# A change to a kernel

A Trainium2 kernel in raw Bass. Each change is traced through the code before it is run; then its result is given, and at the end why.

## The inputs

The reference program's inputs, by name, type and shape:

~~~text
L0_attn_x: float32 [8, 512, 128]
L0_attn_w_qkv: float32 [384, 128]
L0_attn_w_proj: float32 [128, 128]
L0_attn_b_proj: float32 [128]
L0_ffn_gamma: float32 [128]
L0_ffn_beta: float32 [128]
L0_ffn_Wg: float32 [8, 128]
L0_ffn_W1: float32 [8, 128, 512]
L0_ffn_b1: float32 [8, 512]
L0_ffn_W2: float32 [8, 512, 128]
L0_ffn_b2: float32 [8, 128]
L0_c: float32 [8, 128]
L0_wmod: float32 [128, 768]
L1_attn_Wq: float32 [128, 128]
L1_attn_bq: float32 [128]
L1_attn_Wk: float32 [128, 128]
L1_attn_bk: float32 [128]
L1_attn_Wv: float32 [128, 1024]
L1_attn_bv: float32 [1024]
L1_attn_gamma: float32 [128]
L1_attn_beta: float32 [128]
L1_ffn_gate_w: float32 [8, 128]
L1_ffn_expert_w: float32 [8, 128, 128]
L1_c: float32 [8, 128]
L1_wmod: float32 [128, 768]
~~~

## The kernel

This version passes the check below. Parts that the changes do not touch are left out, as marked.

~~~python
import concourse.bass as bass
from concourse import mybir
from contextlib import ExitStack
f32 = mybir.dt.float32
bf16 = mybir.dt.bfloat16
ALU = mybir.AluOpType
ACT = mybir.ActivationFunctionType
AX = mybir.AxisListType
P = 128
B, S, D = 8, 512, 128
PAIRS = B // 2
NT = 2 * S // P
# ... lines 13 to 15 left out
E = 8
F = 512
FC = F // P
H0, DH0 = 16, 8
H1, DH1 = 8, 16
KX = DH0 * H0 + H0
# ... lines 22 to 28 stand in the diff
    def loop(self, i, stage):
        self.base += self.n
        self.i, self.stage, self.per, self.n = i, stage, STEPS[stage], 0
    def end(self, turns):
        assert self.n == self.per, (self.stage, self.n, "steps in a turn, not", self.per)
        self.base, self.i, self.n = self.base + turns * self.per, None, 0
    def count(self, ins):
        ins.then_inc(self.sem, 1)
        self.n += 1
    def wait(self, back=0):
        if self.i is None:
            self.eng.wait_ge(self.sem, self.base + self.n - back)
        else:
            self.eng.wait_ge(self.sem, self.i * self.per + (self.base + self.n - back))
    def link(self, ins):
        self.count(ins)
        self.wait()
def build(nc, io, out):
    ctx = ExitStack()
    with ctx:
        ctx.enter_context(nc.allow_non_contiguous_dma(reason="small weights, laid out by columns once"))
        def sb(name, shape, dt=f32):
            return ctx.enter_context(nc.sbuf_tensor(name, shape, dt))
        def sem(name):
            return ctx.enter_context(nc.semaphore(name))
        X = sb("X", [P, PAIRS * NT, D])
        modb = sb("modb", [P, 2, PAIRS, 6, D])
        gbias = sb("gbias", [P, PAIRS, D])
        identf = sb("identf", [P, P])
# ... lines 58 to 63 left out
        expT = sb("expT", [P, E, D])
        wgT = sb("wgT", [P, E])
# ... lines 66 to 75 stand in the diff
        gam1 = sb("gam1", [P, 1])
        bet1 = sb("bet1", [P, 1])
        wqkv1 = sb("wqkv1", [P, 3, D])
        bqkv1 = sb("bqkv1", [P, 3, D])
        Hb = sb("Hb", [P, NT, D])
        Zb = sb("Zb", [P, NT, D])
        xT = sb("xT", [P, NT * P])
        st = sb("st", [P, NT, 6])
        mom = sb("mom", [P, NT, 2])
# ... lines 85 to 88 left out
        rstd = sb("rstd", [P, NT])
        A1 = sb("A1", [P, 16384])
        A2 = sb("A2", [P, 6144])
        PS = ctx.enter_context(nc.psum_tensor("PS", [P, 8, 512], f32))
        PSf = PS[:, :, :].rearrange("p b n -> p (b n)")
# ... lines 94 to 100 stand in the diff
        a2 = A2[:, :]
        wv_raw = a1[:, 0:8 * D].rearrange("p (o j) -> p o j", j=8)
        bv_raw = a1[:, 8 * D:16 * D].rearrange("p (o j) -> p o j", j=8)
        wmod = a1[:, 16 * D:28 * D].rearrange("p (l n) -> p l n", l=2)
# ... lines 105 to 107 left out
        def modrow(blk, pair, j):
            return modb[:, blk, pair, j, :].unsqueeze(1).broadcast_to([P, NT, D])
        def tiles(buf, pair):
            return buf[:, bass.ds(pair * NT, NT), :]
        s_silu, s_mod, s_modc, s_wT, s_wTc, s_wx = (sem(n) for n in (
            "silu_exp", "mod_in_psum", "mod_copied", "weights_transposed", "weights_copied", "weights_in_place"))
# ... lines 114 to 122 stand in the diff
                                    "qk", "v", "term1", "rest", "terms", "scores", "maxsplit", "maxT", "scoresT",
                                    "probs", "pv", "out", "outT", "x"))
        c_free = [sem(f"c_banks{k}_free") for k in range(2)]
        t_out = [sem(f"c_terms_out{k}") for k in range(2)]
        s_in = [sem(f"c_stacks_in{k}") for k in range(2)]
        m_in = [sem(f"c_max_in{k}") for k in range(2)]
        k_in = sem("c_pattern_in")
        split = [nc.dram_tensor(f"split{k}", [2, 3, P, S], bf16, kind="Internal").ap() for k in range(2)]
        d_h, d_tr, d_hT, d_lg, d_mm, d_sel, d_x, d_out = (
            sem("d_" + n) for n in ("h", "tr", "hT", "logits", "expert", "selected", "x", "out"))
        def stats_and_normalise(v, own, src, dst, turn, done=None):
            for t in range(NT):
                last = nc.vector.bn_stats(st[:, t, :], src(t))
            last.then_inc(stats_ready, 1)
            v.wait_ge(rstd_ready, turn)
            for t in range(NT):
                last = nc.vector.tensor_scalar(dst[:, t, :], src(t), mom[:, t, 0:1], rstd[:, t:t + 1],
                                               ALU.subtract, ALU.mult)
            if done is None:
                own.link(last)
            else:
                last.then_inc(done, 1)
        def moments(p, own, turn):
            tt = nc.gpsimd.tensor_tensor
            p.wait_ge(stats_ready, turn)
            own.count(tt(mom[:, :, :], st[:, :, 1:3], st[:, :, 4:6], ALU.add))
            own.link(tt(dm[:, :], st[:, :, 1], st[:, :, 4], ALU.subtract))
            own.count(tt(mom[:, :, :], mom[:, :, :], scales[:, :, :], ALU.mult))
            own.link(tt(dm[:, :], dm[:, :], half[:, :], ALU.mult))
            own.link(tt(dm[:, :], dm[:, :], dm[:, :], ALU.mult))
            own.link(tt(dm[:, :], dm[:, :], mom[:, :, 1], ALU.add))
            own.link(tt(dm[:, :], dm[:, :], epst[:, :], ALU.add))
            tt(rstd[:, :], dm[:, :], mhalf[:, :], ALU.pow).then_inc(rstd_ready, 1)
        NORMS = {"A": 1, "B": 2, "C": 2, "D": 1}
        NB = {"A": 0}
# ... lines 158 to 172 left out
        oa, o = take(a1, 2 * S, o)
        oaT, o = take(a1, 2 * S, o)
        k_e, k_r, phik, oa = (x.rearrange("p (b c d) -> p b c d", b=2, c=NC) for x in (k_e, k_r, phik, oa))
        vx = vx.rearrange("p (b c d) -> p b c d", b=2, c=NC)
# ... lines 177 to 201 stand in the diff
        kst = [w2f[:, 2048:4096].bitcast(bf16).rearrange("p (h n) -> p h n", h=H1), kst12[:, 0], kst12[:, 1]]
        terms = [m0f.bitcast(bf16)[:, 3072 * k:3072 * (k + 1)].rearrange("p (t j n) -> p t j n", t=2, j=3)
                 for k in range(2)]
        rest = w1f[:, 0:1024].rearrange("p (t n) -> p t n", t=2)
# ... lines 206 to 211 stand in the diff
        mT = sb("mT", [12, 2, S], bf16)
# ... lines 213 to 216 left out
        dm2 = sb("dm2", [P, 1])
# ... lines 218 to 223 stand in the diff
            if k < HEADS:
                ITEMS.append(("s1", k // H1, k % H1))
            if 0 <= k - LAG < HEADS:
                ITEMS.append(("s2", (k - LAG) // H1, (k - LAG) % H1))
# ... lines 228 to 433 left out
        def stage_c_tensor(pe):
# ... lines 435 to 437 left out
            for at, (kind, b, h, n, u) in enumerate(schedule()):
# ... lines 439 to 505 left out
                if kind == "fin":
                    pe.wait_ge(c_ot, 4 * (b + 1))
                    for g in range(2):
                        ps = take(g)
# ... lines 510 to 513 left out
        def transpose_tiles(pe, src, done):
            for t in range(NT):
                last = nc.tensor.transpose(bank(t // 4)[:, P * (t % 4):P * (t % 4) + P], src[:, t, :], identf[:, :])
                if t % 4 == 3:
                    last.then_inc(done, 1)
        @block.sync
        def _(eng):
            eng.dma_start(cT[:, 0, :], io["L0_c"].rearrange("b d -> d b")).then_inc(ld["c"], 16)
            eng.dma_start(cT[:, 1, :], io["L1_c"].rearrange("b d -> d b")).then_inc(ld["c"], 16)
            eng.dma_start(wmod[:, 0, :], io["L0_wmod"]).then_inc(ld["mod"], 16)
            eng.dma_start(wmod[:, 1, :], io["L1_wmod"]).then_inc(ld["mod"], 16)
            for b in range(B):
                eng.dma_start(X[QL * (b % 2):QL * (b % 2 + 1), NT * (b // 2):NT * (b // 2 + 1), :],
                              io["L0_attn_x"][b].rearrange("(h q) d -> q h d", q=QL)).then_inc(ld["x"], 16)
# ... lines 528 to 538 stand in the diff
                for bb in range(2):
                    eng.dma_start(out[2 * pair + bb].rearrange("(h q) d -> q h d", q=QL),
                                  X[QL * bb:QL * (bb + 1), NT * pair:NT * (pair + 1), :]).then_inc(d_out, 16)
            eng.wait_ge(d_out, 16 * B)
        @block.gpsimd
        def _(p):
            own = Own(p, own_p)
            nc.gpsimd.memset(identf[:, :], 0.0).then_inc(own_p, 1)
# ... lines 547 to 558 left out
            for m in (identf, identb):
                own.count(nc.gpsimd.affine_select(out=m[:, :], in_=m[:, :], compare_op=ALU.not_equal, fill=1.0,
                                                  base=0, pattern=[[-1, P]], channel_multiplier=1))
            own.count(nc.gpsimd.tensor_copy(prio[:, :], cwide[:, 0, 0, 0:E].bitcast(mybir.dt.int32)))
            for c0, cols in ((0, [[-DH0, H0], [0, DH0]]), (D, [[-DH0, H0]])):
                part = blockmask[:, c0:c0 + (D if c0 == 0 else H0)]
                own.wait()
                own.count(nc.gpsimd.affine_select(out=part, in_=part, compare_op=ALU.is_ge, fill=0.0, base=0,
                                                  pattern=cols, channel_multiplier=1))
                own.wait()
                own.count(nc.gpsimd.affine_select(out=part, in_=part, compare_op=ALU.is_ge, fill=0.0, base=DH0 - 1,
# ... lines 570 to 575 stand in the diff
                                                  fill=-1.0, base=-4 * i, pattern=[[-1, 4], [0, S]],
                                                  channel_multiplier=1))
            own.wait()
            nc.gpsimd.memset(rstd[:, :], 0.0).then_inc(consts, 1)
# ... lines 580 to 585 stand in the diff
                with p.Fori(0, PAIRS) as i:
                    own.loop(i, "P" + stage)
                    for j in range(k):
                        moments(p, own, i * k + (NB[stage] + j + 1))
                own.end(PAIRS)
        @block.scalar
        def _(a):
            a.dma_start(wqkv_raw, io["L0_attn_w_qkv"].rearrange("(t p) d -> p t d", p=P)).then_inc(ld["w0"], 16)
            a.dma_start(wproj_raw, io["L0_attn_w_proj"]).then_inc(ld["w0"], 16)
            a.dma_start(exp_raw, io["L1_ffn_expert_w"].rearrange("e f h -> f e h")).then_inc(ld["w0"], 16)
            a.dma_start(bproj[:, :], io["L0_attn_b_proj"].unsqueeze(0).broadcast_to([P, D])).then_inc(ld["bc"], 16)
# ... lines 597 to 613 left out
            with a.Fori(0, PAIRS) as i:
# ... lines 615 to 623 left out
                for bb in range(2):
                    a.wait_ge(a_kv, i * 2 + (bb + 1))
                    kv = bank(4 + 2 * bb, 2).rearrange("p (c n) -> p c n", c=NC)
                    nc.scalar.activation(k_e[:, bb], kv[:, :, 0:D], ACT.Exp)
                    nc.scalar.activation(k_r[:, bb], kv[:, :, 0:D], ACT.Relu)
                    nc.scalar.copy(vx[:, bb, :, 0:D], kv[:, :, D:2 * D]).then_inc(a_act, 1)
                for bb in range(2):
# ... lines 631 to 658 stand in the diff
                    a.wait_ge(d_tr, i * 2 + (j + 1))
                    nc.scalar.copy(xT[:, 512 * j:512 * j + 512], bank(j)).then_inc(d_hT, 1)
        @block.vector
        def _(v):
# ... lines 663 to 667 left out
            v.wait_ge(consts, 1)
# ... lines 669 to 701 left out
            for i in range(PAIRS):
# ... lines 703 to 731 left out
                nc.vector.tensor_tensor(Zb[:, :, :], bank(2, 2).rearrange("p (t d) -> p t d", t=NT),
# ... lines 733 to 802 stand in the diff
                own.loop(i, "D")
                xt = tiles(X, i)
                g = gw
                stats_and_normalise(v, own, lambda t: X[:, i * NT + t, :], Zb, i + (NB["D"] + 1))
                own.link(nc.vector.tensor_tensor(Zb[:, :, :], Zb[:, :, :], modrow(1, i, 4), ALU.mult))
                nc.vector.tensor_tensor(Hb[:, :, :], Zb[:, :, :], modrow(1, i, 3), ALU.add).then_inc(d_h, 1)
                v.wait_ge(d_h, i + 1)
                v.wait_ge(d_lg, i + 1)
                lg = bank(2)[:, 0:NT * E].rearrange("p (t e) -> p t e", t=NT)
# ... lines 812 to 814 left out
                own.link(nc.vector.tensor_reduce(g["m1"], g["w"], axis=AX.X, op=ALU.max))
                own.link(nc.vector.tensor_tensor(g["oh1"], g["w"], over_experts(g["m1"]), ALU.is_equal))
# ... lines 817 to 833 left out
        def _(pe):
# ... lines 835 to 855 left out
            for i in range(PAIRS):
# ... lines 857 to 889 left out
                for t in range(NT):
                    last = nc.tensor.matmul(bank(2 + t // 4)[:, D * (t % 4):D * (t % 4) + D], oaT[:, P * t:P * t + P], wprojT,
# ... lines 892 to 953 stand in the diff
                transpose_tiles(pe, Hb, d_tr)
# ... lines 955 to 976 left out
    arrays, io = {}, {}
# ... lines 978 to 980 left out
        io[name] = nc.dram_tensor(f"in_{name}_dram", a.shape, _mybir.dt.from_np(a.dtype), kind="ExternalInput").ap()
# ... lines 982 to 985 left out
~~~

## The check

Each version is built for the chip and then run in the instruction-level simulator with its race detector on. The run must end, and the outputs must be finite and agree with the reference within bounds. A version can fail by a data race, a semaphore race, a deadlock, NaN or inf, wrong values, a read of memory that it has not written, or a refusal by the build. The simulator fills memory that was never written with NaN and refuses most reads of bytes that still belong to an earlier tile. The race detector takes semaphore waits and drains, with what follows from them, as order. Queue order serves between TensorE's matmuls and transposes, except in the row-tile case below; on another engine it does not order a compute instruction's write after an earlier compute instruction's read, whatever the distance. It also counts as data races, when nothing orders them, two engines on one PSUM bank and 32-partition quadrant, reads included; two matmuls from different row tiles of one tiling mode into one bank and quadrant; and two Pool instructions in which different Q7 cores both read or both write the same 16 partitions, the cores being counted from each operand's start partition. A wait on an engine's compute instruction covers its earlier compute instructions. Most reads of SBUF or PSUM bytes last written under another tensor's name are refused, padding included.

## Change 1, to the kernel above

~~~diff
--- before.py
+++ after.py
@@ -22,7 +22,11 @@
 KS = 6 * DH1
 KM = KS + 12
 LAG = 6
-STEPS = {"D": 72, "PA": 7, "PB": 14, "PD": 7}
+TILES = 2 * NT + E - 1
+TG = (TILES + 3) // 4
+WR = 4
+WROW = F + FC * D + FC
+STEPS = {"D": 72, "PA": 7, "PD": 7}
 class Own:
     def __init__(self, eng, sem):
         self.eng, self.sem, self.base, self.n, self.i, self.per = eng, sem, 0, 0, None, 0
@@ -66,10 +70,7 @@
         gateT = sb("gateT", [P, E])
         cT = sb("cT", [P, 2, B])
         cs = sb("cs", [P, 2, B])
-        W1 = sb("W1", [P, E, F])
-        W2 = sb("W2", [P, E, FC, D])
-        b1c = sb("b1c", [P, E, FC])
-        b2r = sb("b2r", [E, D])
+        wbuf = sb("wbuf", [P, 8192])
         bproj = sb("bproj", [P, D])
         gam0 = sb("gam0", [P, 1])
         bet0 = sb("bet0", [P, 1])
@@ -94,7 +95,7 @@
         def bank(b, n=1):
             return PSf[:, 512 * b:512 * (b + n)]
         own_v, own_p, own_a = sem("own_v"), sem("own_p"), sem("own_a")
-        ld = {k: sem("ld_" + k) for k in ("c", "mod", "x", "w0", "wg", "moe", "w1", "v", "bc", "d")}
+        ld = {k: sem("ld_" + k) for k in ("c", "mod", "x", "w0", "wg", "w1", "v", "bc", "d", "wd")}
         consts = sem("consts")
         stats_ready, rstd_ready = sem("stats_ready"), sem("rstd_ready")
         a1 = A1[:, :]
@@ -114,9 +115,16 @@
         a_h, a_tr, a_hT, a_q, a_kv, a_act, a_phi, a_kvx, a_kvb, a_num, a_o, a_oT, a_oTs, a_pr, a_ga = (
             sem("a_" + n) for n in ("h", "tr", "hT", "q", "kv", "act", "phi", "kvx", "kvb", "num", "o", "oT", "oTs",
                                     "proj", "gated"))
-        b_z, b_tr, b_xT, b_lg, b_l, b_e, b_g, b_gT, b_gTs, b_b2, b_mm, b_ge, b_y, b_ac, b_ac0 = (
-            sem("b_" + n) for n in ("z", "tr", "xT", "logits", "shifted", "exp", "gates", "gT", "gTs",
-                                    "b2", "hidden", "gelu", "y", "acc", "acc_begun"))
+        (b_n2, b_h, b_z, b_tr, b_lg, b_l, b_mask, b_rank, b_et, b_pos, b_xt, b_xe, b_mm, b_ge, b_y, b_ye, b_cb,
+         ga_in, zx) = (
+            sem("b_" + n) for n in ("first_norm", "modulated", "z", "tr", "logits", "shifted", "mask", "ranks",
+                                    "tile_experts", "slots", "slots_turned", "slots_scaled", "hidden", "gelu", "y", "y_read",
+                                    "combined", "gathered", "slots_zeroed"))
+        b_free = [sem(f"b_banks{k}_free") for k in range(2)]
+        sc_out = [sem(f"b_scattered{k}") for k in range(2)]
+        ys_out = [sem(f"b_y_stored{k}") for k in range(2)]
+        x_in = [sem(f"b_slots_in{k}") for k in range(3)]
+        w_in = [sem(f"b_weights_in{k}") for k in range(4)]
         (c_ready, c_n2, c_h, c_z, c_tr, c_bq, c_bqs, c_wq, c_qk, c_v, c_t1, c_rest, c_T, c_s1, c_mx, c_mt, c_s2, c_p,
          c_pv, c_ot, c_fT, c_x) = (
             sem("c_" + n) for n in ("ready", "first_norm", "modulated", "z", "tr", "bias_turned", "bias", "wq_in_place",
@@ -177,25 +185,49 @@
         kvb = kvb.rearrange("p (b n) -> p b n", b=2)
         rden = rden.rearrange("p (b c h) -> p b c h", b=2, c=NC)
         xTb = xT[:, :].rearrange("p (b n) -> p b n", b=2)
-        hid = a1[:, 0:2 * FC * 512].rearrange("p (r f n) -> p r f n", r=2, f=FC)
-        acc = a1[:, 4096:4096 + NT * D].rearrange("p (t d) -> p t d", t=NT)
-        gb_ = 4096 + NT * D
+        hs = a1[:, 0:1024].rearrange("p (r f n) -> p r f n", r=2, f=FC)
+        xq = a1[:, 1024:2048].rearrange("p (r n) -> p r n", r=2)
+        ys = a1[:, 2048:3072].rearrange("p (r t d) -> p r t d", r=2, d=D)
+        xg = a1[:, 3072:3072 + 24 * D].rearrange("p (t d) -> p t d", d=D)
+        yt = a1[:, 6144:8192].rearrange("p (k t d) -> p k t d", k=2, d=D)
+        gb_ = 9728
         gw = {}
-        for k in ("l", "p", "w", "oh1", "oh2", "p2", "g"):
+        for k in ("l", "p", "w", "oh1", "oh2", "p2"):
             gw[k] = a1[:, gb_:gb_ + NT * E].rearrange("p (t e) -> p t e", t=NT)
             gb_ += NT * E
-        for k in ("m", "s", "t1", "t2", "m1", "den", "rd", "c1", "c2"):
+        for k in ("m", "s", "t1", "t2", "m1", "den", "rd"):
             gw[k] = a1[:, gb_:gb_ + NT]
             gb_ += NT
-        gates = [gw["g"], a1[:, 13312:13312 + NT * E].rearrange("p (t e) -> p t e", t=NT)]
-        xTs = [xT[:, :], a1[:, 12288:12288 + NT * P]]
-        gTs = a1[0:E, gb_:gb_ + NT * P]
+        def small(n, *shape):
+            nonlocal gb_
+            gb_ += n
+            names = "abc"[:len(shape)]
+            x = a1[:, gb_ - n:gb_]
+            return x.rearrange("p (%s) -> p %s" % (" ".join(names), " ".join(names)), **dict(zip(names, shape))) \
+                if len(shape) > 1 else x
+        mask = small((NT + 1) * E, NT + 1, E)
+        cc = small(4 * NT, 2, 2, NT)
+        sq, pm = small(E * E, E, E), small(NT * E, NT, E)
+        tl, st8, en = small(E), small(E), small(E)
+        ex, ef = small(TILES * (E - 1), TILES, E - 1), small(TILES)
+        posf = small(2 * NT, 2, NT)
+        posi = [small(2 * NT, 2, NT).bitcast(mybir.dt.int32) for _ in range(2)]
+        et = [small(TILES).bitcast(mybir.dt.int32) for _ in range(2)]
+        hb = [Hb[:, :, :], small(NT * D, NT, D)]
+        z2 = [small(NT * D, NT, D) for _ in range(2)]
+        wst = wbuf[:, 0:WR * WROW].rearrange("p (r n) -> p r n", r=WR)
+        upper, ones = small(P), small(P)
+        before, thr = small(E * E, E, E), small(24)
+        b2s = small(WR * D, WR, D)
+        assert gb_ <= 16384
+        wd = nc.dram_tensor("experts_by_row", [E, P, WROW], f32, kind="Internal").ap()
+        xs = [nc.dram_tensor(f"slots_in{k}", [TILES * P, D], f32, kind="Internal").ap() for k in range(2)]
+        yd = [nc.dram_tensor(f"slots_out{k}", [TILES * P, D], f32, kind="Internal").ap() for k in range(2)]
         probs = a1.rearrange("p (r h c n) -> p r h c n", r=2, h=4, c=NC)
         def over_experts(x):
             return x.unsqueeze(2).broadcast_to([P, NT, E])
         prio_b = prio[:, :].unsqueeze(1).broadcast_to([P, NT, E])
-        w1f = W1[:, :, :].rearrange("p e f -> p (e f)")
-        w2f = W2[:, :, :, :].rearrange("p e c d -> p (e c d)")
+        w1f, w2f = wbuf[:, 0:4096], wbuf[:, 4096:8192]
         m0f = modb[:, 0].rearrange("p r j d -> p (r j d)")
         kst12 = sb("kst12", [P, 2, H1, S], bf16)
         qst = [a2.bitcast(bf16)[:, H1 * S * k:H1 * S * (k + 1)].rearrange("p (h n) -> p h n", h=H1) for k in range(3)]
@@ -206,6 +238,7 @@
         vv = w1f[:, 1024:4096].rearrange("p (b c h k) -> p b c h k", b=3, c=NC, h=H1)
         OT = w2f[:, 0:2048].rearrange("p (g r b q) -> p g r b q", g=2, r=8, b=2)
         Fb = wa[:, :, :]
+        zero = kst12[:, 1, 0, 0:2 * D].bitcast(f32)
         mxs = sb("mxs", [P, 2, NC, 4])
         mxr = sb("mxr", [P, NC, 4])
         mxt = sb("mxt", [P, 2, NC, 12], bf16)
@@ -218,6 +251,292 @@
         rd1 = bqkv1[:, 0, 0:64].rearrange("p (g r h) -> p g r h", g=2, r=8)
         def psb(b):
             return bank(b).bitcast(bf16)
+        ITEMS_B = []
+        def route(i, kinds):
+            ITEMS_B.extend((kind, i, 0) for kind in kinds)
+        route(0, ("n1", "n2", "n3", "n4", "tr", "lg", "rank", "sc", "xl"))
+        ITEMS_B.append(("xt", 0, 0))
+        AT = {1: ("n1",), 4: ("n2",), 7: ("n3",), 9: ("n4",), 11: ("tr",), 13: ("lg",), 16: ("rank",), 18: ("sc",),
+              20: ("xl",)}
+        for i in range(PAIRS + 1):
+            for T in range(TILES):
+                if i < PAIRS:
+                    ITEMS_B.append(("e", i, T))
+                    if T % 4 == 2 and T // 4 + 1 < TG:
+                        ITEMS_B.append(("xt", i, T // 4 + 1))
+                    if i + 1 < PAIRS and T == TILES - 1:
+                        ITEMS_B.append(("xt", i + 1, 0))
+                if i and T == 2:
+                    ITEMS_B.append(("ga", i - 1, 0))
+                if i and T == 6:
+                    ITEMS_B.append(("cb", i - 1, 0))
+                if i + 1 < PAIRS:
+                    route(i + 1, AT.get(T, ()))
+        TURN_B = {"n1": 1, "n2": 1, "n3": 2, "n4": 2}
+        RING_B = ("tr", "lg", "rank")
+        use_b, u = {}, 0
+        for item in ITEMS_B:
+            use_b[item] = u
+            u += item[0] in RING_B
+        def pair_b(u):
+            return bank(2 * (u % 2), 2)
+        def b_emptied(eng, kind, i):
+            u = use_b[kind, i, 0]
+            eng.wait_ge(b_free[u % 2], u // 2 + 1)
+        def group_end(T):
+            return T % 4 == 3 or T == TILES - 1
+        def stage_b_sync(eng):
+            regs = {}
+            def weights(n):
+                i, T = divmod(n, TILES)
+                if T == 0:
+                    eng.wait_ge(b_et, i + 1)
+                if n >= WR:
+                    eng.wait_ge(b_y, n - WR + 1)
+                e = eng.value_load(et[i % 2][0:1, T:T + 1], min_val=0, max_val=E - 1)
+                eng.dma_start(wst[:, n % WR, :], wd[bass.ds(e, 1)].rearrange("e p n -> p (e n)")).then_inc(w_in[n % WR], 16)
+                eng.dma_start(b2s[0:1, n % WR, :], io["L0_ffn_b2"][bass.ds(e, 1)]).then_inc(w_in[n % WR], 16)
+            eng.wait_ge(ld["wd"], 16 * (1 + FC + FC))
+            for kind, i, T in ITEMS_B:
+                n, q = TILES * i + T, TG * i + T // 4
+                if kind == "xl":
+                    if i == 0:
+                        for k in range(WR - 1):
+                            weights(k)
+                    eng.wait_ge(sc_out[i % 2], 256 * (i // 2 + 1))
+                    for j in range(3):
+                        lo, hi = 8 * j, min(8 * j + 8, TILES)
+                        if i:
+                            eng.wait_ge(b_xt, TG * (i - 1) + 2 * j + 2)
+                        eng.dma_start(xg[:, lo:hi, :], xs[i % 2][P * lo:P * hi].rearrange("(t p) d -> p t d", p=P))\
+                            .then_inc(x_in[j], 16)
+                if kind == "e":
+                    if n + WR - 1 < TILES * PAIRS:
+                        weights(n + WR - 1)
+                    if T >= 2 and group_end(T - 2) or T == TILES - 1:
+                        for k in [T - 2] * group_end(T - 2) + [T] * (T == TILES - 1):
+                            q = TG * i + k // 4
+                            lo, hi = P * (k // 4 * 4), P * (k + 1)
+                            eng.wait_ge(b_ye, q + 1)
+                            eng.dma_start(yd[i % 2][lo:hi].rearrange("(t p) d -> p t d", p=P),
+                                          ys[:, q % 2, 0:(hi - lo) // P, :]).then_inc(ys_out[q % 2], 16)
+        def stage_b_gpsimd(p, own):
+            turn = NB["B"]
+            for kind, i, T in ITEMS_B:
+                if kind == "n1" or kind == "n3":
+                    moments(p, own, NB["B"] + 2 * i + TURN_B[kind])
+                if kind == "n2":
+                    p.wait_ge(b_n2, i + 1)
+                    own.link(nc.gpsimd.tensor_tensor(Zb[:, :, :], Zb[:, :, :], modrow(0, i, 4), ALU.mult))
+                    nc.gpsimd.tensor_tensor(hb[i % 2], Zb[:, :, :], modrow(0, i, 3), ALU.add).then_inc(b_h, 1)
+                if kind == "sc":
+                    p.wait_ge(b_pos, i + 1)
+                    p.wait_ge(b_z, i + 1)
+                    if i == 0:
+                        p.wait_ge(zx, 32)
+                    for k in range(2):
+                        for t in range(NT):
+                            nc.gpsimd.indirect_dma_start(
+                                xs[i % 2], bass.IndirectOffsetOnAxis(ap=posi[i % 2][:, k, t:t + 1], axis=0),
+                                z2[i % 2][:, t, :], None).then_inc(sc_out[i % 2], 16)
+                if kind == "ga":
+                    for k in range(2):
+                        p.wait_ge(ys_out[k], 16 * 3 * (i + 1))
+                    if i:
+                        p.wait_ge(b_cb, i)
+                    for k in range(2):
+                        for t in range(NT):
+                            nc.gpsimd.indirect_dma_start(
+                                yt[:, k, t, :], None, yd[i % 2],
+                                bass.IndirectOffsetOnAxis(ap=posi[i % 2][:, k, t:t + 1], axis=0)).then_inc(ga_in, 16)
+        def stage_b_scalar(a):
+            for kind, i, T in ITEMS_B:
+                n, q, u = TILES * i + T, TG * i + T // 4, use_b[kind, i, T]
+                if kind == "tr":
+                    a.wait_ge(b_tr, i + 1)
+                    for j in range(2):
+                        last = nc.scalar.activation(xT[:, 512 * j:512 * j + 512], pair_b(u)[:, 512 * j:512 * j + 512],
+                                                    ACT.Identity, bias=bet0[:, :], scale=gam0[:, :])
+                    last.then_inc(b_free[u % 2], 1)
+                if kind == "lg":
+                    a.wait_ge(b_l, i + 1)
+                    nc.scalar.activation(gw["p"], gw["l"], ACT.Exp).then_inc(b_free[u % 2], 1)
+                if kind == "xt":
+                    q = TG * i + T
+                    w = P * min(4, TILES - 4 * T)
+                    a.wait_ge(b_xt, q + 1)
+                    if q >= 2:
+                        a.wait_ge(b_mm, TILES * ((q - 2) // TG) + min(4 * ((q - 2) % TG) + 4, TILES))
+                    nc.scalar.activation(xq[:, q % 2, 0:w], bank(4)[:, 0:w], ACT.Identity, bias=bet0[:, :],
+                                         scale=gam0[:, :]).then_inc(b_xe, 1)
+                if kind == "e":
+                    a.wait_ge(b_mm, n + 1)
+                    if n >= 2:
+                        a.wait_ge(b_y, n - 1)
+                    for fc in range(FC):
+                        last = nc.scalar.activation(hs[:, n % 2, fc, :], bank(5 + n % 2)[:, P * fc:P * fc + P],
+                                                    ACT.Gelu_apprx_tanh, bias=wst[:, n % WR, 2 * F + fc:2 * F + fc + 1])
+                    last.then_inc(b_ge, 1)
+                    for k in [T - 1] * (T > 0 and group_end(T - 1)) + [T] * (T == TILES - 1):
+                        q = TG * i + k // 4
+                        w = P * (k % 4 + 1)
+                        a.wait_ge(b_y, TILES * i + k + 1)
+                        if q >= 2:
+                            a.wait_ge(ys_out[q % 2], 16 * (q // 2))
+                        nc.scalar.copy(ys[:, q % 2, 0:k % 4 + 1, :], bank(7)[:, 0:w].rearrange("p (t d) -> p t d", d=D))\
+                            .then_inc(b_ye, 1)
+        def stage_b_vector(v, own):
+            for kind, i, T in ITEMS_B:
+                u = use_b[kind, i, T]
+                h, z, g = hb[i % 2], z2[i % 2], gw
+                if kind == "n1":
+                    for t in range(NT):
+                        last = nc.vector.bn_stats(st[:, t, :], X[:, i * NT + t, :])
+                    last.then_inc(stats_ready, 1)
+                if kind == "n2":
+                    v.wait_ge(rstd_ready, NB["B"] + 2 * i + 1)
+                    if i:
+                        v.wait_ge(b_h, i)
+                    for t in range(NT):
+                        last = nc.vector.tensor_scalar(Zb[:, t, :], X[:, i * NT + t, :], mom[:, t, 0:1],
+                                                       rstd[:, t:t + 1], ALU.subtract, ALU.mult)
+                    last.then_inc(b_n2, 1)
+                if kind == "n3":
+                    v.wait_ge(b_h, i + 1)
+                    for t in range(NT):
+                        last = nc.vector.bn_stats(st[:, t, :], h[:, t, :])
+                    last.then_inc(stats_ready, 1)
+                if kind == "n4":
+                    v.wait_ge(rstd_ready, NB["B"] + 2 * i + 2)
+                    if i >= 2:
+                        v.wait_ge(sc_out[i % 2], 256 * (i // 2))
+                    for t in range(NT):
+                        last = nc.vector.tensor_scalar(z[:, t, :], h[:, t, :], mom[:, t, 0:1],
+                                                       rstd[:, t:t + 1], ALU.subtract, ALU.mult)
+                    last.then_inc(b_z, 1)
+                if kind == "lg":
+                    v.wait_ge(b_lg, i + 1)
+                    lg = pair_b(u)[:, 0:NT * E].rearrange("p (t e) -> p t e", t=NT)
+                    own.link(nc.vector.tensor_reduce(g["m"], lg, axis=AX.X, op=ALU.max))
+                    nc.vector.tensor_tensor(g["l"], lg, over_experts(g["m"]), ALU.subtract).then_inc(b_l, 1)
+                    b_emptied(v, "lg", i)
+                    own.link(nc.vector.tensor_reduce(g["s"], g["p"], axis=AX.X, op=ALU.add))
+                    own.link(nc.vector.reciprocal(g["s"], g["s"]))
+                    own.link(nc.vector.tensor_tensor(g["p"], g["p"], over_experts(g["s"]), ALU.mult))
+                    def first_of_largest(p, t, oh):
+                        own.link(nc.vector.tensor_reduce(g[t], g[p], axis=AX.X, op=ALU.max))
+                        own.link(nc.vector.tensor_tensor(g["w"], g[p], over_experts(g[t]), ALU.is_ge))
+                        own.link(nc.vector.tensor_tensor(g["w"], g["w"], prio_b, ALU.mult))
+                        own.link(nc.vector.tensor_reduce(g["m1"], g["w"], axis=AX.X, op=ALU.max))
+                        own.link(nc.vector.tensor_tensor(g[oh], g["w"], over_experts(g["m1"]), ALU.is_equal))
+                    first_of_largest("p", "t1", "oh1")
+                    own.link(nc.vector.scalar_tensor_tensor(out=g["p2"], in0=g["oh1"], scalar=-4.0, in1=g["p"],
+                                                            op0=ALU.mult, op1=ALU.add))
+                    first_of_largest("p2", "t2", "oh2")
+                    nc.vector.tensor_tensor(mask[:, 0:NT, :], g["oh1"], g["oh2"], ALU.add).then_inc(b_mask, 1)
+                    own.link(nc.vector.scalar_tensor_tensor(out=g["den"], in0=g["t1"], scalar=1e-9, in1=g["t2"],
+                                                            op0=ALU.add, op1=ALU.add))
+                    own.link(nc.vector.reciprocal(g["rd"], g["den"]))
+                    own.count(nc.vector.tensor_tensor(cc[:, i % 2, 0, :], g["t1"], g["rd"], ALU.mult))
+                    own.link(nc.vector.tensor_tensor(cc[:, i % 2, 1, :], g["t2"], g["rd"], ALU.mult))
+                if kind == "rank":
+                    v.wait_ge(b_rank, i + 1)
+                    R = pair_b(u)[:, 0:(NT + 1) * E].rearrange("p (t e) -> p t e", e=E)
+                    own.link(nc.vector.tensor_tensor(sq[:, :, :], R[:, NT, :].unsqueeze(2).broadcast_to([P, E, 8]),
+                                                     thr[:, 0:8].unsqueeze(1).broadcast_to([P, E, 8]), ALU.is_gt))
+                    own.link(nc.vector.tensor_reduce(tl[:, :], sq[:, :, :], axis=AX.X, op=ALU.add))
+                    own.link(nc.vector.tensor_tensor(sq[:, :, :], tl[:, :].unsqueeze(1).broadcast_to([P, E, E]),
+                                                     before, ALU.mult))
+                    own.link(nc.vector.tensor_reduce(st8[:, :], sq[:, :, :], axis=AX.X, op=ALU.add))
+                    nc.vector.tensor_tensor(pm[:, :, :], R[:, 0:NT, :], st8[:, :].unsqueeze(1).broadcast_to([P, NT, E]),
+                                            ALU.add).then_inc(b_free[u % 2], 1)
+                    own.link(nc.vector.scalar_tensor_tensor(out=en[:, :], in0=tl[:, :], scalar=float(P), in1=st8[:, :],
+                                                            op0=ALU.mult, op1=ALU.add))
+                    own.link(nc.vector.tensor_tensor(
+                        ex[:, :, :], thr[:, 0:TILES].unsqueeze(2).broadcast_to([P, TILES, E - 1]),
+                        en[:, 0:E - 1].unsqueeze(1).broadcast_to([P, TILES, E - 1]), ALU.is_ge))
+                    own.link(nc.vector.tensor_reduce(ef[:, :], ex[:, :, :], axis=AX.X, op=ALU.add))
+                    if i >= 2:
+                        v.wait_ge(w_in[(TILES * (i - 1) - 1) % WR], 32 * ((TILES * (i - 1) - 1) // WR + 1))
+                    nc.vector.tensor_copy(et[i % 2], ef[:, :]).then_inc(b_et, 1)
+                    v.wait_ge(b_free[u % 2], u // 2 + 1)
+                    for k, oh in enumerate(("oh1", "oh2")):
+                        own.link(nc.vector.tensor_tensor(g["w"], pm[:, :, :], g[oh], ALU.mult))
+                        own.link(nc.vector.tensor_reduce(posf[:, k, :], g["w"], axis=AX.X, op=ALU.add))
+                    if i >= 2:
+                        v.wait_ge(ga_in, 256 * (i - 1))
+                    nc.vector.tensor_copy(posi[i % 2], posf[:, :, :]).then_inc(b_pos, 1)
+                if kind == "cb":
+                    xt = tiles(X, i)
+                    v.wait_ge(ga_in, 256 * (i + 1))
+                    for t in range(NT):
+                        own.count(nc.vector.scalar_tensor_tensor(out=yt[:, 0, t, :], in0=yt[:, 0, t, :],
+                                                                 scalar=cc[:, i % 2, 0, t:t + 1], in1=h[:, t, :],
+                                                                 op0=ALU.mult, op1=ALU.add))
+                    for t in range(NT):
+                        own.wait(NT - 1)
+                        own.count(nc.vector.scalar_tensor_tensor(out=yt[:, 0, t, :], in0=yt[:, 1, t, :],
+                                                                 scalar=cc[:, i % 2, 1, t:t + 1], in1=yt[:, 0, t, :],
+                                                                 op0=ALU.mult, op1=ALU.add))
+                    own.wait()
+                    own.link(nc.vector.tensor_tensor(yt[:, 0], yt[:, 0], modrow(0, i, 5), ALU.mult))
+                    nc.vector.tensor_tensor(xt, xt, yt[:, 0], ALU.add).then_inc(b_cb, 1)
+                    v.wait_ge(b_cb, i + 1)
+        def stage_b_tensor(pe):
+            for kind, i, T in ITEMS_B:
+                n, q, u = TILES * i + T, TG * i + T // 4, use_b[kind, i, T]
+                ps = pair_b(u)
+                if kind in RING_B and u >= 2:
+                    pe.wait_ge(b_free[u % 2], u // 2)
+                if kind == "tr":
+                    pe.wait_ge(b_z, i + 1)
+                    for t in range(NT):
+                        last = nc.tensor.transpose(ps[:, P * t:P * t + P], z2[i % 2][:, t, :], identf[:, :])
+                    last.then_inc(b_tr, 1)
+                if kind == "lg":
+                    b_emptied(pe, "tr", i)
+                    for t in range(NT):
+                        last = nc.tensor.matmul(ps[:, E * t:E * t + E], xT[:, P * t:P * t + P], wgT[:, :],
+                                                start=True, stop=True)
+                    last.then_inc(b_lg, 1)
+                if kind == "rank":
+                    pe.wait_ge(b_mask, i + 1)
+                    nc.tensor.matmul(ps[:, 0:(NT + 1) * E], upper, mask[:, :, :].rearrange("p t e -> p (t e)"),
+                                     start=True, stop=False)
+                    for t in range(NT):
+                        last = nc.tensor.matmul(
+                            ps[:, E * (t + 1):E * (NT + 1)].rearrange("p (t e) -> p t e", e=E), ones,
+                            mask[:, t, :].unsqueeze(1).broadcast_to([P, NT - t, E]), start=False, stop=(t == NT - 1))
+                    last.then_inc(b_rank, 1)
+                if kind == "xt":
+                    q = TG * i + T
+                    if T % 2 == 0:
+                        pe.wait_ge(x_in[T // 2], 16 * (i + 1))
+                    if q:
+                        pe.wait_ge(b_xe, q)
+                    for t in range(min(4, TILES - 4 * T)):
+                        last = nc.tensor.transpose(bank(4)[:, P * t:P * t + P], xg[:, 4 * T + t, :], identf[:, :])
+                    last.then_inc(b_xt, 1)
+                if kind == "e":
+                    if T % 4 == 0:
+                        pe.wait_ge(b_xe, q + 1)
+                    pe.wait_ge(w_in[n % WR], 32 * (n // WR + 1))
+                    if n >= 2:
+                        pe.wait_ge(b_ge, n - 1)
+                    for fc in range(FC):
+                        last = nc.tensor.matmul(bank(5 + n % 2)[:, P * fc:P * fc + P], wst[:, n % WR, P * fc:P * fc + P],
+                                                xq[:, q % 2, P * (T % 4):P * (T % 4) + P], start=True, stop=True)
+                    last.then_inc(b_mm, 1)
+                    for k in [T - 1] * (T > 0) + [T] * (T == TILES - 1):
+                        m, y = TILES * i + k, bank(7)[:, P * (k % 4):P * (k % 4) + P]
+                        if k % 4 == 0 and TG * i + k // 4:
+                            pe.wait_ge(b_ye, TG * i + k // 4)
+                        pe.wait_ge(b_ge, m + 1)
+                        nc.tensor.matmul(y, ones[0:1, :], b2s[0:1, m % WR, :], start=True, stop=False)
+                        for fc in range(FC):
+                            last = nc.tensor.matmul(y, hs[:, m % 2, fc, :], wst[:, m % WR, F + D * fc:F + D * fc + D],
+                                                    start=False, stop=(fc == FC - 1))
+                        last.then_inc(b_y, 1)
         HEADS, GROUPS = B * H1, 2 * B
         ITEMS = [(kind, 0, 0) for kind in ("n1", "n2", "n3", "n4", "tr", "p1")]
         for k in range(4 * GROUPS + 11 + LAG):
@@ -528,11 +847,17 @@
             eng.dma_start(a1[:, 8 * D:16 * D], io["L1_attn_bv"].unsqueeze(0).broadcast_to([P, 8 * D]))\
                .then_inc(ld["v"], 16)
             eng.dma_start(a1[:, 0:8 * D], io["L1_attn_Wv"]).then_inc(ld["v"], 16)
-            eng.dma_start(W1[:, :, :], io["L0_ffn_W1"].rearrange("e d f -> d e f")).then_inc(ld["moe"], 16)
-            eng.dma_start(W2[:, :, :, :], io["L0_ffn_W2"].rearrange("e (c p) d -> p e c d", p=P))\
-               .then_inc(ld["moe"], 16)
-            eng.dma_start(b2r[:, :], io["L0_ffn_b2"]).then_inc(ld["moe"], 16)
-            eng.dma_start(b1c[:, :, :], io["L0_ffn_b1"].rearrange("e (c p) -> p e c", p=P)).then_inc(ld["moe"], 16)
+            eng.dma_start(wd[:, :, 0:F], io["L0_ffn_W1"]).then_inc(ld["wd"], 16)
+            for c in range(FC):
+                eng.dma_start(wd[:, :, F + D * c:F + D * c + D], io["L0_ffn_W2"][:, P * c:P * c + P, :])\
+                   .then_inc(ld["wd"], 16)
+                eng.dma_start(wd[:, :, F + FC * D + c:F + FC * D + c + 1],
+                              io["L0_ffn_b1"][:, P * c:P * c + P].unsqueeze(2)).then_inc(ld["wd"], 16)
+            eng.wait_ge(consts, 1)
+            for k in range(2):
+                eng.dma_start(xs[k].rearrange("(t p) d -> p t d", p=P),
+                              zero[:, :].unsqueeze(1).broadcast_to([P, TILES, D])).then_inc(zx, 16)
+            stage_b_sync(eng)
             stage_c_sync(eng)
             for pair in range(PAIRS):
                 eng.wait_ge(d_x, pair + 1)
@@ -570,6 +895,17 @@
                                                   pattern=[[-s, n] for s, n in cols], channel_multiplier=-1))
             own.wait()
             own.count(nc.gpsimd.memset(kpat, 0.0))
+            own.count(nc.gpsimd.memset(zero, 0.0))
+            own.count(nc.gpsimd.memset(ones, 1.0))
+            own.count(nc.gpsimd.memset(upper, 1.0))
+            own.count(nc.gpsimd.memset(before, float(P)))
+            own.count(nc.gpsimd.iota(thr.bitcast(mybir.dt.int32), [[P, 24]], base=0, channel_multiplier=0))
+            own.wait()
+            own.count(nc.gpsimd.affine_select(out=upper, in_=upper, compare_op=ALU.is_gt, fill=0.0, base=0,
+                                              pattern=[[1, P]], channel_multiplier=-1))
+            own.count(nc.gpsimd.affine_select(out=before, in_=before, compare_op=ALU.is_gt, fill=0.0,
+                                              base=0, pattern=[[1, E], [-1, E]], channel_multiplier=0))
+            own.count(nc.gpsimd.tensor_copy(thr, thr.bitcast(mybir.dt.int32)))
             for i in range(3):
                 own.wait()
                 own.count(nc.gpsimd.affine_select(out=kpat, in_=kpat, compare_op=ALU.not_equal,
@@ -580,6 +916,9 @@
             p.wait_ge(consts, 1)
             for stage in "ABCD":
                 k = NORMS[stage]
+                if stage == "B":
+                    stage_b_gpsimd(p, own)
+                    continue
                 if stage == "C":
                     stage_c_gpsimd(p, own)
                     continue
@@ -631,28 +970,7 @@
                     a.wait_ge(a_oT, i * 2 + (bb + 1))
                     nc.scalar.copy(oaT.rearrange("p (t b q) -> p b t q", b=2, t=NT)[:, bb],
                                    bank(bb).rearrange("p (t q) -> p t q", t=NT)).then_inc(a_oTs, 1)
-            def scale_b(i):
-                for j in range(2):
-                    a.wait_ge(b_tr, i * 2 + (j + 1))
-                    nc.scalar.activation(xTs[i % 2][:, 512 * j:512 * j + 512], bank(j), ACT.Identity,
-                                         bias=bet0[:, :], scale=gam0[:, :]).then_inc(b_xT, 1)
-            def exp_b(i):
-                a.wait_ge(b_l, i + 1)
-                nc.scalar.activation(gw["p"], gw["l"], ACT.Exp).then_inc(b_e, 1)
-            scale_b(0)
-            exp_b(0)
-            for i in range(PAIRS):
-                for n in range(2 * E):
-                    if i + 1 < PAIRS and n == 8:
-                        scale_b(i + 1)
-                    if i + 1 < PAIRS and n == 12:
-                        exp_b(i + 1)
-                    for fc in range(FC):
-                        a.wait_ge(b_mm, i * 64 + (4 * n + fc + 1))
-                        if fc == 0 and n >= 2:
-                            a.wait_ge(b_y, i * 16 + (n - 1))
-                        nc.scalar.activation(hid[:, n % 2, fc, :], bank(4 + fc), ACT.Gelu_apprx_tanh,
-                                             bias=b1c[:, n % E, fc:fc + 1]).then_inc(b_ge, 1)
+            stage_b_scalar(a)
             stage_c_scalar(a)
             with a.Fori(0, PAIRS) as i:
                 for j in range(2):
@@ -733,70 +1051,8 @@
                                         modrow(0, i, 2), ALU.mult).then_inc(a_ga, 1)
                 v.wait_ge(a_ga, i + 1)
                 own.link(nc.vector.tensor_tensor(xt, xt, Zb[:, :, :], ALU.add))
-            def norms_b(i):
-                xt = tiles(X, i)
-                stats_and_normalise(v, own, lambda t: X[:, i * NT + t, :], Zb, i * 2 + (NB["B"] + 1))
-                own.link(nc.vector.tensor_tensor(Zb[:, :, :], Zb[:, :, :], modrow(0, i, 4), ALU.mult))
-                own.link(nc.vector.tensor_tensor(Hb[:, :, :], Zb[:, :, :], modrow(0, i, 3), ALU.add))
-                own.link(nc.vector.tensor_tensor(Zb[:, :, :], Hb[:, :, :], modrow(0, i, 5), ALU.mult))
-                own.link(nc.vector.tensor_tensor(xt, xt, Zb[:, :, :], ALU.add))
-                stats_and_normalise(v, own, lambda t: Hb[:, t, :], Zb, i * 2 + (NB["B"] + 2), b_z)
-            def gates_b(i):
-                g = dict(gw, g=gates[i % 2])
-                v.wait_ge(b_lg, i + 1)
-                lg = bank(0)[:, 0:NT * E].rearrange("p (t e) -> p t e", t=NT)
-                own.link(nc.vector.tensor_reduce(g["m"], lg, axis=AX.X, op=ALU.max))
-                nc.vector.tensor_tensor(g["l"], lg, over_experts(g["m"]), ALU.subtract).then_inc(b_l, 1)
-                v.wait_ge(b_e, i + 1)
-                own.link(nc.vector.tensor_reduce(g["s"], g["p"], axis=AX.X, op=ALU.add))
-                own.link(nc.vector.reciprocal(g["s"], g["s"]))
-                own.link(nc.vector.tensor_tensor(g["p"], g["p"], over_experts(g["s"]), ALU.mult))
-                def first_of_largest(p, t, oh):
-                    own.link(nc.vector.tensor_reduce(g[t], g[p], axis=AX.X, op=ALU.max))
-                    own.link(nc.vector.tensor_tensor(g["w"], g[p], over_experts(g[t]), ALU.is_ge))
-                    own.link(nc.vector.tensor_tensor(g["w"], g["w"], prio_b, ALU.mult))
-                    own.link(nc.vector.tensor_reduce(g["m1"], g["w"], axis=AX.X, op=ALU.max))
-                    own.link(nc.vector.tensor_tensor(g[oh], g["w"], over_experts(g["m1"]), ALU.is_equal))
-                first_of_largest("p", "t1", "oh1")
-                own.link(nc.vector.scalar_tensor_tensor(out=g["p2"], in0=g["oh1"], scalar=-4.0, in1=g["p"],
-                                                        op0=ALU.mult, op1=ALU.add))
-                first_of_largest("p2", "t2", "oh2")
-                own.link(nc.vector.scalar_tensor_tensor(out=g["den"], in0=g["t1"], scalar=1e-9, in1=g["t2"],
-                                                        op0=ALU.add, op1=ALU.add))
-                own.link(nc.vector.reciprocal(g["rd"], g["den"]))
-                own.count(nc.vector.tensor_tensor(g["c1"], g["t1"], g["rd"], ALU.mult))
-                own.link(nc.vector.tensor_tensor(g["c2"], g["t2"], g["rd"], ALU.mult))
-                own.count(nc.vector.tensor_tensor(g["oh1"], g["oh1"], over_experts(g["c1"]), ALU.mult))
-                own.link(nc.vector.tensor_tensor(g["oh2"], g["oh2"], over_experts(g["c2"]), ALU.mult))
-                nc.vector.tensor_tensor(g["g"], g["oh1"], g["oh2"], ALU.add).then_inc(b_g, 1)
-            def turned_b(i):
-                v.wait_ge(b_gT, i + 1)
-                nc.vector.tensor_copy(gTs, bank(0, 2)[0:E, :]).then_inc(b_gTs, 1)
-            norms_b(0)
-            gates_b(0)
-            turned_b(0)
-            for i in range(PAIRS):
-                xt = tiles(X, i)
-                v.wait_ge(b_b2, i + 1)
-                nc.vector.tensor_copy(acc, bank(0, 2).rearrange("p (t d) -> p t d", t=NT)).then_inc(b_ac0, 1)
-                v.wait_ge(b_ac0, i + 1)
-                for n in range(2 * E):
-                    if i + 1 < PAIRS and n == 3:
-                        norms_b(i + 1)
-                    if i + 1 < PAIRS and n == 10:
-                        gates_b(i + 1)
-                    if i + 1 < PAIRS and n == 15:
-                        turned_b(i + 1)
-                    v.wait_ge(b_y, i * 16 + (n + 1))
-                    for t in range(4):
-                        tt = 4 * (n // E) + t
-                        last = nc.vector.scalar_tensor_tensor(
-                            out=acc[:, tt, :], in0=bank(2 + n % 2)[:, D * t:D * t + D],
-                            scalar=gates[i % 2][:, tt, n % E:n % E + 1], in1=acc[:, tt, :], op0=ALU.mult, op1=ALU.add)
-                    last.then_inc(b_ac, 1)
-                    v.wait_ge(b_ac, i * 16 + (n + 1))
-                own.link(nc.vector.tensor_tensor(acc, acc, modrow(0, i, 5), ALU.mult))
-                own.link(nc.vector.tensor_tensor(xt, xt, acc, ALU.add))
+            own.link(nc.vector.memset(mask[:, NT, :], 0.0))
+            stage_b_vector(v, own)
             stage_c_vector(v, own)
             v.wait_ge(c_x, PAIRS)
             with v.Fori(0, PAIRS) as i:
@@ -892,62 +1148,7 @@
                                             start=True, stop=True)
                 last.then_inc(a_pr, 1)
             pe.wait_ge(ld["wg"], 96)
-            pe.wait_ge(ld["moe"], 64)
-            def tokens_b(i):
-                pe.wait_ge(b_z, i + 1)
-                if i:
-                    pe.wait_ge(b_ac0, i)
-                transpose_tiles(pe, Zb, b_tr)
-            def logits_b(i):
-                pe.wait_ge(b_xT, i * 2 + 2)
-                for t in range(NT):
-                    last = nc.tensor.matmul(bank(0)[:, E * t:E * t + E], xTs[i % 2][:, P * t:P * t + P], wgT[:, :],
-                                            start=True, stop=True)
-                last.then_inc(b_lg, 1)
-            def gates_t(i):
-                pe.wait_ge(b_g, i + 1)
-                for t in range(NT):
-                    last = nc.tensor.transpose(bank(0, 2)[0:E, P * t:P * t + P], gates[i % 2][:, t, :], identf[:, :])
-                last.then_inc(b_gT, 1)
-            def bias_b(i):
-                pe.wait_ge(b_gTs, i + 1)
-                for t in range(NT):
-                    last = nc.tensor.matmul(bank(0, 2)[:, D * t:D * t + D], gTs[:, P * t:P * t + P], b2r[:, :],
-                                            start=True, stop=True)
-                last.then_inc(b_b2, 1)
-            tokens_b(0)
-            logits_b(0)
-            gates_t(0)
-            bias_b(0)
-            for i in range(PAIRS):
-                def hidden(n):
-                    for fc in range(FC):
-                        if n:
-                            pe.wait_ge(b_ge, i * 64 + (4 * (n - 1) + fc + 1))
-                        nc.tensor.matmul(bank(4 + fc), W1[:, n % E, P * fc:P * fc + P],
-                                         xTs[i % 2][:, 512 * (n // E):512 * (n // E) + 512], start=True, stop=True)\
-                            .then_inc(b_mm, 1)
-                def second(n):
-                    pe.wait_ge(b_ge, i * 64 + 4 * (n + 1))
-                    if i * 16 + n >= 2:
-                        pe.wait_ge(b_ac, i * 16 + (n - 1))
-                    for t in range(4):
-                        for fc in range(FC):
-                            last = nc.tensor.matmul(bank(2 + n % 2)[:, D * t:D * t + D],
-                                                    hid[:, n % 2, fc, P * t:P * t + P], W2[:, n % E, fc, :],
-                                                    start=(fc == 0), stop=(fc == FC - 1))
-                    last.then_inc(b_y, 1)
-                for n in range(2 * E):
-                    hidden(n)
-                    if n:
-                        second(n - 1)
-                    if i + 1 < PAIRS:
-                        for at, part in ((8, tokens_b), (10, logits_b), (14, gates_t)):
-                            if n == at:
-                                part(i + 1)
-                second(2 * E - 1)
-                if i + 1 < PAIRS:
-                    bias_b(i + 1)
+            stage_b_tensor(pe)
             stage_c_tensor(pe)
             with pe.Fori(0, PAIRS) as i:
                 pe.wait_ge(d_h, i + 1)
~~~

### Trace

1. The diff, in order.
 - Constants: TILES = 2\*8+7 = 23, TG = 6, WR = 4, WROW = 512+512+4 = 1028; "PB" leaves STEPS.
 - Buffers: W1, W2, b1c and b2r go; `wbuf` [P, 8192] comes.
 - Semaphores: "moe" becomes "wd"; a new b_ set, with `b_free`, `sc_out`, `ys_out`, `x_in`, `w_in`.
 - The A1 layout: `hs`, `xq`, `ys`, `xg`, `yt`, `gw`, `small(...)` pieces, `hb`, `z2`, `wst`, constants; DRAM `wd`, `xs`, `yd`; `w1f`/`w2f` on wbuf; `zero` in kst12.
 - ITEMS_B and the five stage_b functions: PSUM banks 0-3 (ring), 4, 5/6, 7.
 - Sync: weights re-laid in `wd`, `xs` zeroed.
 - Pool: constants, stage B replaced. Scalar, vector, tensor: old stage B out, new in.

2. Layout of A1. `gw` runs from 9728 by 6\*64 and 7\*8 to 10168. Then mask 72 gives 10240, cc 32 gives 10272, sq and pm 10400, tl/st8/en 10424, ex 161 gives 10585, ef 10608, posf 10624, posi 10656, et 10702, the second `hb` 11726, `z2` 13774, upper/ones 14030, before 14094, thr 14118, b2s 14630. That meets `assert gb_ <= 16384`. `xg` is 3072 to 6144, `yt` 6144 to 8192; nothing overlaps. wst takes 4112 of 8192 columns. The raw weight regions and stage A's takes are partly left out, so the survival of the early constants cannot be fully shown.

3. Item order, run by hand. Prologue: n1, n2, n3, n4, tr, lg, rank, sc, xl, xt for pair 0. Loop i = 0: e(0,T), with pair 1's n1 at T=1, n2 at 4, n3 at 7, n4 at 9, tr 11, lg 13, rank 16, sc 18, xl 20. Loop i = 1: ga(0) at T=2, cb(0) at T=6, and pair 2's n1 at T=1, n2 at T=4, n3 at T=7. Loop i = 4 holds only ga(3) and cb(3).

4. Ring banks. Uses are u = 0 tr(0), 1 lg(0), 2 rank(0), 3 tr(1). PE waits `b_free[u % 2], u // 2`: u=2 needs b_free[0] ≥ 1, given by the scalar tr read. The lg bank is read by vector, then Exp after `b_l` increments b_free[1]. Increments from scalar and vector on one semaphore are chained through PE, so a mix-up of increments is excluded.

5. Routing arithmetic. `upper` keeps 1 where column > partition, giving an exclusive rank; the `ones` matmuls add mask tile t to column blocks t+1 to 8, and block 8 starts from zeroed mask[:, NT]. tl counts thresholds 0, 128, ..., 896 below the count, so it is the ceiling. st8 sums 128\*tl over earlier experts; at most 16+7 = 23 tiles. The slots are right. One first_mm covers all 72 columns, so the later matmuls add, by the PSUM rules of the Trainium skill.

6. Weights. At sync e(n), weights(n+3) waits b_y ≥ n; y(n-1) is issued in PE's e(n), which needs weights n, already issued. At n+3 = 23 the wait is b_et ≥ 2, given by rank(1) at T=16, before T=20. No cycle appears. w_in is 32 per use, and a slot is refilled only after b_y, which follows PE's w_in wait.

7. Bank 7 and the stores. PE writes y(3) in e(4), scalar copies in e(4) after b_y ≥ 4, sync stores at T=5; PE starts the next group after b_ye. T=22 stores tiles 20 to 22. Six stores per pair, three per parity, matching `16 * 3 * (i + 1)`. K=1 bias matmuls and K=128 matmuls share a bank, but not as two row tiles of one tiling mode.

8. DRAM slots. xl(i) waits 256 on sc_out: 16 scatters of 16. Can sc(2) overwrite xs[0] under xl(0)? PE's rank(2) follows xt(0, ·), which waited x_in; b_rank, then b_pos lead to Pool, so that is ordered. yd[0] for pair 2 comes after rank(2) on vector, which follows cb(0) and its ga_in wait; ordered too. xs is wholly zeroed and zx waited before the first scatter.

9. Double buffers kept over pairs. `posi[0]` for pair 2 waits ga_in ≥ 256; `et[0]` waits the w_in of tile 22; `z2[0]` at n4(2) waits sc_out[0] ≥ 256; cc[:, 0] is rewritten at lg(2), T=13, after cb(0) on the vector queue with completed waits (`v.wait_ge(b_cb, i + 1)`). These close.

10. That leaves `hb`, two buffers. Writer: Pool's n2, `nc.gpsimd.tensor_tensor(hb[i % 2], Zb[:, :, :], modrow(0, i, 3), ALU.add).then_inc(b_h, 1)`, whose only cross-engine wait is `p.wait_ge(b_n2, i + 1)`. Last reader of pair i's copy: vector's cb(i), `scalar=cc[:, i % 2, 0, t:t + 1], in1=h[:, t, :]`, with `h = hb[i % 2]`. Does cb(0) finish before n2(2) writes hb[0]?

11. By step 3, in loop i = 1 vector issues n2(2) at T=4, raising b_n2 to 3, and only then cb(0) at T=6. Pool's order is ga(0), moments n1's part before it, then n2(2). Pool passes b_n2 ≥ 3 and writes hb[0] = Hb with pair 2's values. Vector's cb(0) waits only `ga_in, 256 * (i + 1)` = 256, which are DMA completions of gathers issued before Pool's write. Pool's write waits nothing from cb(0); cb(0) waits nothing for b_h = 3, which comes first in n3(2) at T=7.

12. Could another chain order them? Pool's own.link inside n2 counts Pool's instructions alone. b_n2 carries vector history up to n2(2), which lies before cb(0). The ga_in increments carry at most Pool history up to ga(0), which lies before n2(2). So neither direction is ordered: Pool writes and vector reads the same bytes of Hb. The same pairing returns for cb(1) and n2(3) on hb[1]. The values also suffer if Pool gets there first, since the residual for pair 0 would use pair 2's h; vector's cb(0) must wait for gathers, so Pool may well be first.

13. Remaining places. yt is written by gathers after `p.wait_ge(b_cb, i)` and read after ga_in. `xq` parity waits b_mm of group q-2; `hs` waits b_y ≥ n-1; bank 5/6 waits b_ge. `st`, `mom` and `rstd` pass through stats_ready and rstd_ready in the order n1, n3 on both engines. Zb at n2 waits b_h of the former pair. The new operands keep Pool off PSUM and vector to one PSUM input.

14. Weighing. The unordered pair on `hb` is fixed by the item list (n2 at T=4, cb at T=6) and stands on every schedule; the wrong residual is the consequence of one interleaving of it. No build fault or deadlock was found in the printed lines. The forecast is a data race between Pool's n2(2) write and vector's cb(0) read of hb[0].

Verdict before the run: it fails with a data race (chance of passing: 5 in 100).

### Result

The version failed with a data race.

~~~text
RaceCondition: Single-core race (core 0)
WRITE(Hb) without proper synchronization with prior op READ(Hb) which is DVE instruction #336, but this WRITE is only synchronized with DVE instructions through #335.
Prior Instruction I-4988 : DVE TensorScalarPtr wait:S[b_gathered]>=256 out=[dt.float32@A1_set+6144:[[16384, 128], [1, 128]]] in=[dt.float32@A1_set+6144:[[16384, 128], [1, 128]], dt.float32@A1_set+10240:[[16384, 128], [1, 1]], dt.float32@Hb_set:[[1024, 128], [1, 128]]] op0=AluOpType.mult reverse0=False op1=AluOpType.add reverse1=False apply_transpose=False is_tensor_scalar_addr=False is_scalar_tensor_tensor=True is_tensor_tensor_scan=False negate_second_output=False  update:S[own_v]++1
Current Instruction I-2448 :  PL TensorTensor wait:S[own_p]>=94 out=[dt.float32@Hb_set:[[1024, 128], [1, 1024]]] in=[dt.float32@Zb_set:[[1024, 128], [1, 1024]], dt.float32@modb_set+1920:[[6144, 128], [0, 8], [1, 128]]] op=AluOpType.add  update:S[b_modulated]++1
~~~

## Trying a fix

Steps 10 to 12 found it: DVE #336 (I-4988, `b_gathered` >= 256) is cb(0)'s read of Hb, and I-2448 is Pool's n2(2) write, ordered only through #335. Pool needs `b_cb` >= i - 1 before refilling `hb[i % 2]`; that wait keeps the item order.

~~~diff
--- before.py
+++ after.py
@@ -328,4 +328,6 @@
                 if kind == "n2":
                     p.wait_ge(b_n2, i + 1)
+                    if i >= 2:
+                        p.wait_ge(b_cb, i - 1)
                     own.link(nc.gpsimd.tensor_tensor(Zb[:, :, :], Zb[:, :, :], modrow(0, i, 4), ALU.mult))
                     nc.gpsimd.tensor_tensor(hb[i % 2], Zb[:, :, :], modrow(0, i, 3), ALU.add).then_inc(b_h, 1)
~~~

`b_cb` >= i - 1 is raised by the last instruction of cb(i - 2), so it covers every read of that half of `hb`, for n2(2) and n2(3) alike. Pool has already issued ga(i - 2), and vector reaches cb(i - 2) before n3(i) waits for `b_h`, so no cycle forms. No own count changes. The remaining risk is a later fault hidden by this one, such as the reuse of `et` or the left-out entry to stage C. Chance of passing: 72 in 100.

The patched version passed the check.

The run confirms that this one wait orders n2(2) and n2(3) after the reads of `hb` in cb(0) and cb(1); the patched version was not run on a chip. It cures the fault. Placed before the `Zb` multiply, which does not touch `hb`, it also holds that multiply back; before the add alone would serve. Listing cb ahead of n2, so that `b_n2` carries the order, is another way.

## Why change 1 failed

The deciding rule is in the Trainium skill's architecture page: engines run in parallel, and unsynchronised access to the same memory is a real hazard. Before the change vector both wrote and read `Hb`, linked by its own semaphore, and `norms_b` added the residual at once, so no late reader of it was left. A chip could be harmed, since pair 0's residual could take pair 2's values (not run).

The trace in hindsight. The forecast was right, and steps 10 to 12 decided it. Three slips do not touch the finding. Step 1 lists `wst` under "The A1 layout", but `wst` is cut from `wbuf`; `hb[0]`, in the same list, is the tensor `Hb`, and only `hb[1]` lies in A1. Step 8 says "xl(i) waits 256 on sc_out"; the code waits `256 * (i // 2 + 1)`, so 512 for pairs 2 and 3. Step 6 says "y(n-1) is issued in PE's e(n)"; where e(n) opens a pair (T = 0), `[T - 1] * (T > 0)` is empty and y(n-1) was already issued in e(n-1), which only eases the wait. Step 2 left early constants open because of left-out lines; the patched version's pass settles that in the simulator. Step 12's second pairing, cb(1) with n2(3) on `hb[1]`, is not in the message; the patch covers it too, with `b_cb` at 2. Step 12's "Pool may well be first" is a guess.

To carry over. When a change spreads work over a software pipeline with rotating buffers, check for each buffer that its next writer is ordered after the last reader, by a wait of its own or through a chain of other waits, and compare their places in the item list on each engine.
